# A change to a kernel

A Trainium2 kernel in Tile for eight cores. Each change is traced through the code before it is run; then its result is given, and at the end why.

## The inputs

From the reference program:

~~~python
kernel_name = 'mk_adaln_ffn_d2_seqx_r4_0bfec2'
~~~

The reference program's inputs, by name, type and shape, before any split over the cores:

~~~text
x: bfloat16 [64, 64, 1024]
cond_128: bfloat16 [64, 128]
fside_S_0: bfloat16 [64]
L0_cond_weight: bfloat16 [64, 16, 9]
L0_cond_c_weight: bfloat16 [64, 128]
L0_ffn_base_w: bfloat16 [1024, 1024]
L0_ffn_base_b: bfloat16 [1024]
L0_ffn_A: bfloat16 [64, 1024]
L0_ffn_B: bfloat16 [16, 1024, 64]
L0_ffn_router_w: bfloat16 [16, 1024]
L1_cond_W0: bfloat16 [128, 128]
L1_cond_b0: bfloat16 [128]
L1_cond_W1: bfloat16 [128, 128]
L1_cond_b1: bfloat16 [128]
L1_cond_W2: bfloat16 [128, 8]
L1_cond_b2: bfloat16 [8]
L1_cond_weight: bfloat16 [8, 64, 64, 1]
L1_cond_bias_k: bfloat16 [8, 64]
L1_ffn_base_W: bfloat16 [1024, 1024]
L1_ffn_gate_W: bfloat16 [28, 1024]
L1_ffn_lora_A: bfloat16 [28, 8, 1024]
L1_ffn_lora_B: bfloat16 [28, 1024, 8]
~~~

## The kernel

This version passes the check below.

~~~python
from concourse import bass, mybir
from concourse.masks import make_identity
BF = mybir.dt.bfloat16
F32 = mybir.dt.float32
ALU = mybir.AluOpType
ACT = mybir.ActivationFunctionType
AX = mybir.AxisListType
CORES = ("core_a", "core_b", "hbm")
def input_shard_spec():
    return {
        "x": (CORES, None, None),
        "cond_128": (CORES, None),
        "L0_ffn_base_w": (CORES, None),
        "L0_ffn_A": (CORES, None),
        "L0_ffn_router_w": (CORES, None),
        "L0_ffn_B": (None, CORES, None),
        "L1_ffn_base_W": (CORES, None),
        "L1_ffn_gate_W": (None, CORES),
        "L1_ffn_lora_A": (None, None, CORES),
        "L1_ffn_lora_B": (None, CORES, None),
    }
def kernel(tc, ins, outs):
    nc = tc.nc
    PE = mybir.EngineType.PE
    out = outs[0]
    NT = 4
    with (
        nc.allow_low_precision("bf16 activations"),
        nc.allow_non_contiguous_dma("small strided loads"),
        tc.tile_pool(name="const", bufs=1) as cp,
        tc.tile_pool(name="work", bufs=2) as wp,
        tc.tile_pool(name="acc", bufs=4, space=bass.MemoryType.PSUM) as accp,
        tc.tile_pool(name="tp", bufs=2, space=bass.MemoryType.PSUM) as tpp,
        tc.tile_pool(name="sm", bufs=2, space=bass.MemoryType.PSUM) as smp,
    ):
        def acc():
            return accp.tile([128, 512], F32, tag="acc", name="acc")
        def tpb():
            return tpp.tile([128, 1024], BF, tag="tp", name="tpb")
        def sm():
            return smp.tile([128, 512], F32, tag="sm", name="smp")
        def ct(shape, dt, name):
            return cp.tile(shape, dt, name=name, tag=name)
        xp = [ct([128, 1032], BF, f"xp{t}") for t in range(NT)]
        cw = ct([64, 144], BF, "cw")
        nw = cp.tile([128, 1024], BF, name="nw", tag="n2k", bufs=4)
        nar = cp.tile([10, 1024], BF, name="nar", tag="n2k", bufs=4)
        nB = cp.tile([128, 16, 64], BF, name="nB", tag="n2k", bufs=4)
        nW = cp.tile([128, 1024], BF, name="nW", tag="n2k", bufs=4)
        nla = [ct([112, 128], BF, f"nla{q}") for q in range(2)]
        ng_ = ct([28, 128], BF, "ng")
        nlb = ct([128, 28, 8], BF, "nlb")
        nc.sync.dma_start(out=cw[:], in_=ins["L0_cond_weight"].rearrange("o c k -> o (c k)"))
        nc.scalar.dma_start(out=nw[:], in_=ins["L0_ffn_base_w"][:, :])
        nc.scalar.dma_start(out=nar[0:8, :], in_=ins["L0_ffn_A"][:, :])
        nc.scalar.dma_start(out=nar[8:10, :], in_=ins["L0_ffn_router_w"][:, :])
        xf = ins["x"].rearrange("n c l -> (n c) l")
        for t in range(NT):
            nc.sync.dma_start(out=xp[t][:, 4:1028], in_=xf[t * 128:(t + 1) * 128, :])
        nc.scalar.dma_start(out=nB[:], in_=ins["L0_ffn_B"].rearrange("e o r -> o e r"))
        nc.scalar.dma_start(out=nW[:], in_=ins["L1_ffn_base_W"][:, :])
        la = ins["L1_ffn_lora_A"].rearrange("e r d -> (e r) d")
        for q in range(2):
            nc.sync.dma_start(out=nla[q][:], in_=la[q * 112:(q + 1) * 112, :])
        nc.sync.dma_start(out=ng_[:], in_=ins["L1_ffn_gate_W"][:, :])
        nc.sync.dma_start(out=nlb[:], in_=ins["L1_ffn_lora_B"].rearrange("e o r -> o e r"))
        cnat = ct([8, 128], BF, "cnat")
        ccw = ct([64, 128], BF, "ccw")
        fsb = ct([128, 64], BF, "fsb")
        w0 = ct([128, 128], BF, "w0")
        w1 = ct([128, 128], BF, "w1")
        w2 = ct([128, 8], BF, "w2")
        b0 = ct([128, 1], BF, "b0")
        b1 = ct([128, 1], BF, "b1")
        b2 = ct([8, 8], BF, "b2")
        bk = ct([8, 64], BF, "bk")
        wd = ct([128, 4, 2, 64], BF, "wd")
        bbb = ct([128, 1024], BF, "bbb")
        nc.gpsimd.dma_start(out=cnat[:], in_=ins["cond_128"][:, :])
        nc.gpsimd.dma_start(out=ccw[:], in_=ins["L0_cond_c_weight"][:, :])
        nc.gpsimd.dma_start(out=fsb[:], in_=ins["fside_S_0"][:].partition_broadcast(128))
        nc.gpsimd.dma_start(out=w0[:], in_=ins["L1_cond_W0"][:, :])
        nc.gpsimd.dma_start(out=w1[:], in_=ins["L1_cond_W1"][:, :])
        nc.gpsimd.dma_start(out=w2[:], in_=ins["L1_cond_W2"][:, :])
        nc.gpsimd.dma_start(out=b0[:], in_=ins["L1_cond_b0"][:].unsqueeze(1))
        nc.gpsimd.dma_start(out=b1[:], in_=ins["L1_cond_b1"][:].unsqueeze(1))
        nc.gpsimd.dma_start(out=b2[:], in_=ins["L1_cond_b2"][:].partition_broadcast(8))
        nc.gpsimd.dma_start(out=bk[:], in_=ins["L1_cond_bias_k"][:, :])
        wk = ins["L1_cond_weight"].rearrange("(h k) o i u -> (k o) h (i u)", k=2)
        for d in range(2):
            nc.gpsimd.dma_start(out=wd[:, :, d, :], in_=wk)
        nc.gpsimd.dma_start(out=bbb[:], in_=ins["L0_ffn_base_b"][:].partition_broadcast(128))
        ident = ct([128, 128], BF, "ident")
        make_identity(nc, ident[:])
        for t in range(NT):
            nc.vector.memset(xp[t][:, 0:4], 0.0)
            nc.vector.memset(xp[t][:, 1028:1032], 0.0)
        R = ct([16, 4, 23, 16], BF, "R")
        nc.vector.memset(R[:], 0.0)
        Sx = [cp.tile([128, 8, 130], BF, name=f"Sx{t}", tag="Sx", bufs=4) for t in range(NT)]
        edge = ct([64, 32], BF, "edge")
        xe = ins["x"].rearrange("n (g c) l -> c (n g) l", g=4)
        for q in range(4):
            nc.sync.dma_start(out=edge[16 * q:16 * q + 16, :], in_=xe[:, :, 1020 + q])
        BD = ct([128, 4, 128], BF, "BD")
        nc.vector.memset(BD[:], 0.0)
        W1 = ct([128, 8, 1104], BF, "W1")
        W2 = ct([128, 8, 1024], BF, "W2")
        W3 = ct([128, 8, 1532], BF, "W3")
        S1 = ct([128, 1104], BF, "S1")
        S2 = ct([128, 1024], BF, "S2")
        S3 = ct([128, 1532], BF, "S3")
        OG = [ct([128, 8, 1024], BF, f"OG{t}") for t in range(NT)]
        with tc.collective(
            replica_groups=[list(range(8))],
            shared_outs=[W1[:], W2[:], W3[:], *[o[:] for o in OG]],
            sems=7,
        ) as cc, tc.manual_schedule(engines={PE}):
            pr = tpb()
            cwv = cw[:].rearrange("o (c k) -> o k c", k=9)
            for k in range(9):
                nc.tensor.transpose(pr[0:16, k * 64:(k + 1) * 64], cwv[:, k, :], ident[0:64, 0:64])
            nc.vector.tensor_copy(
                out=R[:, :, 7:16, :].rearrange("c g k o -> c k g o"),
                in_=pr[0:16, 0:576].rearrange("c (k g o) -> c k g o", k=9, g=4),
            )
            T = ct([128, 2, 4, 128], BF, "T")
            for q in range(8):
                for b in range(2):
                    eng = nc.sync if q % 2 == 0 else nc.scalar
                    eng.dma_start(
                        out=T[16 * q:16 * q + 16, b, :, :],
                        in_=R[:, :, 8 * b + q:8 * b + q + 8, :].rearrange("c g u o -> c g (u o)"),
                    )
            p1 = tpb()
            nwv = nw[:].rearrange("o (j p) -> o p j", p=8)
            for p in range(8):
                nc.tensor.transpose(p1[:, p * 128:(p + 1) * 128], nwv[:, 7 - p, :], ident[:])
            S1v = S1[:].rearrange("j (p f) -> j p f", p=8)
            nc.vector.tensor_copy(out=S1v[:, :, 0:128], in_=p1[:].rearrange("j (p f) -> j p f", p=8))
            p1b = tpb()
            narv = nar[:].rearrange("o (j p) -> o p j", p=8)
            for p in range(8):
                nc.tensor.transpose(p1b[:, p * 10:(p + 1) * 10], narv[:, 7 - p, :], ident[0:10, 0:10])
            nc.vector.tensor_copy(out=S1v[:, :, 128:138], in_=p1b[:, 0:80].rearrange("j (p f) -> j p f", p=8))
            i1 = cc.remote_dma_broadcast_einops(W1[:], S1[:], remote_sem=cc.sems[0], repeat="R p f -> S p R f")
            cc.wait_inc(cc.sems[0], i1, acquire=[W1[:]])
            p2 = tpb()
            for c in range(8):
                nc.tensor.transpose(
                    p2[:, c * 128:(c + 1) * 128],
                    nB[:, 2 * c:2 * c + 2, :].rearrange("o e r -> o (e r)"), ident[:])
            nc.scalar.copy(out=S2[:], in_=p2[:])
            i2 = cc.remote_dma_broadcast_einops(W2[:], S2[:], remote_sem=cc.sems[1], repeat="R p f -> S p R f")
            cc.wait_inc(cc.sems[1], i2, acquire=[W2[:]])
            p3 = tpb()
            for c in range(8):
                nc.tensor.transpose(p3[:, c * 128:(c + 1) * 128], nW[:, c * 128:(c + 1) * 128], ident[:])
            nc.scalar.copy(out=S3[:, 0:1024], in_=p3[:])
            p3b = tpb()
            for q in range(2):
                nc.tensor.transpose(p3b[:, q * 112:(q + 1) * 112], nla[q][:], ident[0:112, 0:112])
            nc.tensor.transpose(p3b[:, 224:252], ng_[:], ident[0:28, 0:28])
            nlbv = nlb[:].rearrange("o e r -> o (e r)")
            for q in range(2):
                nc.tensor.transpose(
                    p3b[0:112, 256 + q * 128:256 + (q + 1) * 128], nlbv[:, q * 112:(q + 1) * 112], ident[:])
            nc.vector.memset(S3[96:128, 1276:1532], 0.0)
            nc.vector.tensor_copy(out=S3[:, 1024:1276], in_=p3b[:, 0:252])
            nc.vector.tensor_copy(out=S3[0:112, 1276:1532], in_=p3b[0:112, 256:512])
            i3 = cc.remote_dma_broadcast_einops(W3[:], S3[:], remote_sem=cc.sems[2], repeat="R p f -> S p R f")
            cc.wait_inc(cc.sems[2], i3, acquire=[W3[:]])
            pc = tpb()
            nc.tensor.transpose(pc[:, 0:8], cnat[:], ident[0:8, 0:8])
            nc.tensor.transpose(pc[:, 8:72], ccw[:], ident[0:64, 0:64])
            cT = ct([128, 72], BF, "cT")
            nc.vector.tensor_copy(out=cT[:], in_=pc[:, 0:72])
            cTb = cp.tile([128, 8, 128], BF, name="cTb", tag="bb")
            nc.vector.tensor_copy(out=cTb[:], in_=cT[:, 0:8].unsqueeze(2).broadcast_to([128, 8, 128]))
            px = acc()
            for n in range(8):
                nc.tensor.matmul(px[:, n * 64:(n + 1) * 64], lhsT=cTb[:, n, :], rhs=cT[:, 8:72], start=True, stop=True)
            ctxb = ct([128, 8, 64], F32, "ctxb")
            nc.vector.tensor_tensor(
                out=ctxb[:], in0=px[:].rearrange("p (n o) -> p n o", n=8),
                in1=fsb[:].unsqueeze(1).broadcast_to([128, 8, 64]), op=ALU.add)
            h = cT[:, 0:8]
            for i, (w, b) in enumerate(((w0, b0), (w1, b1))):
                ph = sm()
                nc.tensor.matmul(ph[:, 0:8], lhsT=w[:], rhs=h, start=True, stop=True)
                hT_ = ct([128, 8], BF, f"hmlp{i}")
                nc.scalar.activation(out=hT_[:], in_=ph[:, 0:8], func=ACT.Gelu, bias=b[:])
                h = hT_[:]
            pa = sm()
            nc.tensor.matmul(pa[0:8, 0:8], lhsT=h, rhs=w2[:], start=True, stop=True)
            al = ct([8, 8], F32, "al")
            nc.vector.tensor_tensor(out=al[:], in0=pa[0:8, 0:8], in1=b2[:], op=ALU.add)
            am = ct([8, 1], F32, "am")
            nc.vector.reduce_max(out=am[:], in_=al[:], axis=AX.X)
            nc.vector.tensor_scalar_mul(out=am[:], in0=am[:], scalar1=-1.0)
            ae = ct([8, 8], F32, "ae")
            asum = ct([8, 1], F32, "asum")
            nc.scalar.activation(out=ae[:], in_=al[:], func=ACT.Exp, bias=am[:], accum_out=asum[:])
            nc.vector.reciprocal(out=asum[:], in_=asum[:])
            att = ct([8, 8], BF, "att")
            nc.vector.tensor_scalar_mul(out=att[:], in0=ae[:], scalar1=asum[:])
            pt = tpb()
            nc.tensor.transpose(pt[0:8, 0:8], att[:], ident[0:8, 0:8])
            attT = ct([8, 8], BF, "attT")
            nc.vector.tensor_copy(out=attT[:], in_=pt[0:8, 0:8])
            attTb = cp.tile([8, 8, 128], BF, name="attTb", tag="bb")
            nc.vector.tensor_copy(out=attTb[:], in_=attT[:].unsqueeze(2).broadcast_to([8, 8, 128]))
            pb = acc()
            for n in range(8):
                nc.tensor.matmul(pb[:, n * 64:(n + 1) * 64], lhsT=attTb[:, n, :], rhs=bk[:], start=True, stop=True)
            aggb = ct([128, 8, 64], F32, "aggb")
            nc.vector.tensor_copy(out=aggb[:], in_=pb[:].rearrange("p (n o) -> p n o", n=8))
            sel = ct([8, 4, 2, 64], BF, "sel")
            nc.vector.memset(sel[:], 1.0)
            nc.gpsimd.affine_select(
                out=sel[:], in_=sel[:], compare_op=ALU.is_equal, fill=0.0, base=0,
                pattern=[[-2, 4], [-1, 2], [0, 64]], channel_multiplier=1)
            ps = sm()
            for c in range(4):
                nc.tensor.matmul(ps[:, c * 8:(c + 1) * 8], lhsT=sel[:, c, :, :].rearrange("k h o -> k (h o)"),
                                 rhs=attT[:], start=True, stop=True)
            attb = ct([128, 4, 8], BF, "attb")
            nc.vector.tensor_copy(out=attb[:], in_=ps[:, 0:32].rearrange("p (c n) -> p c n", c=4))
            i64 = ct([128, 64], BF, "i64")
            nc.vector.tensor_tensor(out=i64[:], in0=ident[:, 0:64], in1=ident[:, 64:128], op=ALU.add)
            D = ct([128, 4, 8, 64], BF, "D")
            for c in range(4):
                nc.gpsimd.tensor_tensor(
                    out=D[:, c, :, :], in0=i64[:].unsqueeze(1).broadcast_to([128, 8, 64]),
                    in1=attb[:, c, :].unsqueeze(2).broadcast_to([128, 8, 64]), op=ALU.mult)
            pg = acc()
            for c in range(4):
                nc.tensor.matmul(pg[:], lhsT=wd[:, c, :, :].rearrange("p d i -> p (d i)"),
                                 rhs=D[:, c, :, :].rearrange("p n o -> p (n o)"), start=(c == 0), stop=(c == 3))
            pgv = pg[:].rearrange("p (t n o) -> p t n o", t=4, n=2)
            nc.vector.tensor_copy(out=BD[0:64, :, 0:64], in_=pgv[0:64, :, 0, :])
            nc.vector.tensor_copy(out=BD[64:128, :, 64:128], in_=pgv[64:128, :, 1, :])
            xb = [xp[t][:, 4:1028] for t in range(NT)]
            for t in range(NT):
                nc.vector.tensor_copy(out=Sx[t][0:64, :, 128:129], in_=edge[:, 8 * t:8 * t + 8].unsqueeze(2))
                nc.vector.memset(Sx[t][64:128, :, 128:129], 0.0)
            hT = [ct([128, 8, 128], BF, f"hT{t}") for t in range(NT)]
            def conv_in(t):
                pq = tpb()
                for q in range(8):
                    nc.tensor.transpose(pq[:, q * 128:(q + 1) * 128], xp[t][:, q:q + 1024:8], ident[:])
                nc.gpsimd.tensor_tensor(out=xb[t], in0=xb[t], in1=bbb[:], op=ALU.add)
                xT = wp.tile([128, 8, 8, 16], BF, tag="xT", name="xT")
                pv = pq[:].rearrange("j (q n c) -> j q n c", q=8, n=8)
                xv = xT[:].rearrange("j n q c -> j q n c")
                nc.scalar.copy(out=xv[:, 0:4], in_=pv[:, 0:4])
                nc.vector.tensor_copy(out=xv[:, 4:8], in_=pv[:, 4:8])
                pq2 = tpb()
                for n in range(8):
                    nc.tensor.transpose(
                        pq2[:, n * 128:(n + 1) * 128], xT[:, n, :, :].rearrange("j q c -> j (q c)"), ident[:])
                pv2 = pq2[:].rearrange("p (n j) -> p n j", n=8)
                nc.scalar.copy(out=Sx[t][:, 0:4, 0:128], in_=pv2[:, 0:4, :])
                nc.vector.tensor_copy(out=Sx[t][:, 4:8, 0:128], in_=pv2[:, 4:8, :])
            def conv_mm(t):
                for n in range(2):
                    po = acc()
                    for g in range(4):
                        for b in range(2):
                            nc.tensor.matmul(
                                po[:, g * 128:(g + 1) * 128], lhsT=Sx[t][:, 4 * n + g, b:b + 128],
                                rhs=T[:, b, g, :], start=(b == 0), stop=(b == 1))
                    nc.vector.tensor_tensor(
                        out=hT[t][:, :, n * 64:(n + 1) * 64].rearrange("j p (g o) -> j g p o", g=4),
                        in0=po[:].rearrange("j (g p o) -> j g p o", g=4, p=8),
                        in1=ctxb[:, 2 * t + n, :].rearrange("j (g o) -> j g o", g=4).unsqueeze(2)
                        .broadcast_to([128, 4, 8, 16]),
                        op=ALU.add)
            conv_in(0)
            for t in range(NT):
                if t + 1 < NT:
                    conv_in(t + 1)
                conv_mm(t)
            W1v = W1[:].rearrange("j r (p f) -> j r p f", p=8)
            x1 = [cp.tile([128, 1024], BF, name=f"x1{t}", tag="n2k", bufs=4) for t in range(NT)]
            yT = [ct([128, 8, 128], BF, f"yT{t}") for t in range(2)]
            st = {}
            def topk_gate(lg, n, eps, scale):
                m8 = wp.tile([128, 8], F32, tag="m8", name="m8")
                nc.vector.max(out=m8[:], in_=lg)
                nm = wp.tile([128, 1], F32, tag="nm", name="nm")
                nc.vector.tensor_scalar_mul(out=nm[:], in0=m8[:, 0:1], scalar1=-1.0)
                E = wp.tile([128, n], F32, tag=f"E{n}", name="E")
                Z = wp.tile([128, 1], F32, tag="Z", name="Z")
                Ev = E[:].rearrange("p (a b) -> p a b", b=lg.shape[2]) if len(lg.shape) == 3 else E[:]
                nc.scalar.activation(out=Ev, in_=lg, func=ACT.Exp, bias=nm[:], accum_out=Z[:])
                Em = wp.tile([128, n], F32, tag=f"Em{n}", name="Em")
                s = wp.tile([128, 1], F32, tag="s", name="s")
                Emv = Em[:].rearrange("p (a b) -> p a b", b=lg.shape[2]) if len(lg.shape) == 3 else Em[:]
                nc.vector.scalar_tensor_tensor(
                    out=Emv, in0=lg, scalar=m8[:, 1:2], in1=Ev, op0=ALU.is_ge, op1=ALU.mult, accum_out=s[:])
                if eps:
                    nc.vector.scalar_tensor_tensor(
                        out=s[:], in0=Z[:], scalar=eps, in1=s[:], op0=ALU.mult, op1=ALU.add)
                r = wp.tile([128, 1], F32, tag="r", name="r")
                nc.vector.reciprocal(out=r[:], in_=s[:])
                nc.vector.tensor_scalar_mul(out=r[:], in0=r[:], scalar1=scale)
                return Em, r
            def logits0(t):
                ps0 = sm()
                pv = ps0[:, 0:80].rearrange("p (r f) -> p r f", r=8)
                for p in range(8):
                    nc.tensor.matmul(pv, lhsT=hT[t][:, p, :], rhs=W1v[:, :, p, 128:138],
                                     start=(p == 0), stop=(p == 7))
                Em, r = topk_gate(pv[:, :, 8:10], 16, 1e-6, 0.5)
                hs = wp.tile([128, 64], BF, tag="hs", name="hs")
                nc.vector.tensor_scalar_mul(
                    out=hs[:].rearrange("p (a b) -> p a b", a=8), in0=pv[:, :, 0:8], scalar1=r[:])
                P = wp.tile([128, 16, 64], BF, tag="P", name="P")
                nc.vector.tensor_tensor(
                    out=P[:], in0=hs[:].unsqueeze(1).broadcast_to([128, 16, 64]),
                    in1=Em[:].unsqueeze(2).broadcast_to([128, 16, 64]), op=ALU.mult)
                st["P", t] = P
            def base0(t):
                a = [acc(), acc()]
                st["a", t] = a
                def half(h, ps):
                    av = a[h][:].rearrange("p (r f) -> p r f", r=4)
                    for p in ps:
                        nc.tensor.matmul(av, lhsT=hT[t][:, p, :], rhs=W1v[:, 4 * h:4 * h + 4, p, 0:128],
                                         start=(p == 0), stop=False)
                half(0, range(8))
                half(1, range(4))
                P = st["P", t]
                pp = tpb()
                for c in range(8):
                    nc.tensor.transpose(pp[:, c * 128:(c + 1) * 128],
                                        P[:, 2 * c:2 * c + 2, :].rearrange("p e r -> p (e r)"), ident[:])
                PT = wp.tile([128, 8, 128], BF, tag="PT", name="PT")
                ppv = pp[:].rearrange("p (c m) -> p c m", c=8)
                nc.scalar.copy(out=PT[:, 0:4, :], in_=ppv[:, 0:4, :])
                nc.vector.tensor_copy(out=PT[:, 4:8, :], in_=ppv[:, 4:8, :])
                st["PT", t] = PT
                half(1, range(4, 8))
            def delta0(t):
                a, PT = st["a", t], st["PT", t]
                for h in range(2):
                    av = a[h][:].rearrange("p (r f) -> p r f", r=4)
                    for c in range(8):
                        nc.tensor.matmul(av, lhsT=PT[:, c, :], rhs=W2[:, 4 * h:4 * h + 4, c * 128:(c + 1) * 128],
                                         start=False, stop=(c == 7))
                    nc.vector.tensor_tensor(out=x1[t][:, h * 512:(h + 1) * 512], in0=a[h][:],
                                            in1=xb[t][:, h * 512:(h + 1) * 512], op=ALU.add)
            def cond1(t):
                y = yT[t % 2]
                for h in range(2):
                    py = acc()
                    for c in range(4):
                        d = 4 * h + c
                        nc.tensor.matmul(py[:, c * 128:(c + 1) * 128], lhsT=x1[t][:, d * 128:(d + 1) * 128],
                                         rhs=BD[:, t, :], start=True, stop=True)
                    nc.vector.tensor_tensor(
                        out=y[:, 4 * h:4 * h + 4, :], in0=py[:].rearrange("p (c m) -> p c m", c=4),
                        in1=aggb[:, 2 * t:2 * t + 2, :].rearrange("p n o -> p (n o)").unsqueeze(1)
                        .broadcast_to([128, 4, 128]), op=ALU.add)
            def logits1(t):
                y = yT[t % 2]
                ps1 = sm()
                for c in range(8):
                    nc.tensor.matmul(ps1[:, 0:252], lhsT=y[:, c, :], rhs=W3[:, c, 1024:1276],
                                     start=(c == 0), stop=(c == 7))
                Em, r = topk_gate(ps1[:, 224:252], 28, 0.0, 2.0)
                G = wp.tile([128, 28], F32, tag="G", name="G")
                nc.vector.tensor_scalar_mul(out=G[:], in0=Em[:], scalar1=r[:])
                H = wp.tile([128, 28, 8], BF, tag="H", name="H")
                nc.vector.tensor_tensor(
                    out=H[:], in0=ps1[:, 0:224].rearrange("p (e r) -> p e r", e=28),
                    in1=G[:].unsqueeze(2).broadcast_to([128, 28, 8]), op=ALU.mult)
                st["H", t] = H
            def base1(t):
                y = yT[t % 2]
                H = st["H", t]
                a = [acc(), acc()]
                def half(h):
                    av = a[h][:].rearrange("p (r f) -> p r f", r=4)
                    for c in range(8):
                        nc.tensor.matmul(av, lhsT=y[:, c, :], rhs=W3[:, 4 * h:4 * h + 4, c * 128:(c + 1) * 128],
                                         start=(c == 0), stop=False)
                half(0)
                pp = tpb()
                for q in range(2):
                    nc.tensor.transpose(pp[0:112, q * 128:(q + 1) * 128],
                                        H[:, 14 * q:14 * q + 14, :].rearrange("p e r -> p (e r)"), ident[:])
                HT = wp.tile([112, 2, 128], BF, tag="HT", name="HT")
                nc.scalar.copy(out=HT[:], in_=pp[0:112, 0:256].rearrange("p (q m) -> p q m", q=2))
                half(1)
                ot = wp.tile([128, 1024], BF, tag="ot", name="ot")
                for h in range(2):
                    av = a[h][:].rearrange("p (r f) -> p r f", r=4)
                    for q in range(2):
                        nc.tensor.matmul(
                            av, lhsT=HT[:, q, :],
                            rhs=W3[0:112, 4 * h:4 * h + 4, 1276 + q * 128:1276 + (q + 1) * 128],
                            start=False, stop=(q == 1))
                    nc.vector.tensor_tensor(out=ot[:, h * 512:(h + 1) * 512], in0=a[h][:],
                                            in1=x1[t][:, h * 512:(h + 1) * 512], op=ALU.add)
                og = OG[t]
                inc = cc.remote_dma_broadcast_einops(og[:], ot[:], remote_sem=cc.sems[3 + t],
                                                     repeat="R p f -> S p R f")
                cc.wait_inc(cc.sems[3 + t], inc, acquire=[og[:]])
                ov = out.rearrange("(r t n) c l -> t (n c) r l", r=8, t=NT)
                nc.sync.dma_start(out=ov[t], in_=og[:])
            logits0(0)
            for t in range(NT):
                base0(t)
                if t > 0:
                    logits1(t - 1)
                delta0(t)
                if t + 1 < NT:
                    logits0(t + 1)
                cond1(t)
                if t > 0:
                    base1(t - 1)
            logits1(NT - 1)
            base1(NT - 1)
~~~

## The check

Each version is built for the chip and then run in the instruction-level simulator with its race detector on. The run must end, and the outputs must be finite and agree with the reference within bounds. A version can fail by a data race, a semaphore race, a deadlock, NaN or inf, wrong values, a read of memory that it has not written, or a refusal by the build. The simulator fills memory that was never written with NaN and refuses most reads of bytes that still belong to an earlier tile. Tile gives a tile its slot at its first write; tiles of one tag take their slots in the order in which the code first writes them, while other ready work may be reordered; a deadlock over slots is found when the kernel is built.

## Change 1, to the kernel above

~~~diff
--- before.py
+++ after.py
@@ -29,6 +29,7 @@
         nc.allow_non_contiguous_dma("small strided loads"),
         tc.tile_pool(name="const", bufs=1) as cp,
         tc.tile_pool(name="work", bufs=2) as wp,
+        tc.tile_pool(name="dr", bufs=1, space=bass.MemoryType.DRAM) as dp,
         tc.tile_pool(name="acc", bufs=4, space=bass.MemoryType.PSUM) as accp,
         tc.tile_pool(name="tp", bufs=2, space=bass.MemoryType.PSUM) as tpp,
         tc.tile_pool(name="sm", bufs=2, space=bass.MemoryType.PSUM) as smp,
@@ -41,6 +42,8 @@
             return smp.tile([128, 512], F32, tag="sm", name="smp")
         def ct(shape, dt, name):
             return cp.tile(shape, dt, name=name, tag=name)
+        ident = ct([128, 128], BF, "ident")
+        make_identity(nc, ident[:])
         xp = [ct([128, 1032], BF, f"xp{t}") for t in range(NT)]
         cw = ct([64, 144], BF, "cw")
         nw = cp.tile([128, 1024], BF, name="nw", tag="n2k", bufs=4)
@@ -50,20 +53,6 @@
         nla = [ct([112, 128], BF, f"nla{q}") for q in range(2)]
         ng_ = ct([28, 128], BF, "ng")
         nlb = ct([128, 28, 8], BF, "nlb")
-        nc.sync.dma_start(out=cw[:], in_=ins["L0_cond_weight"].rearrange("o c k -> o (c k)"))
-        nc.scalar.dma_start(out=nw[:], in_=ins["L0_ffn_base_w"][:, :])
-        nc.scalar.dma_start(out=nar[0:8, :], in_=ins["L0_ffn_A"][:, :])
-        nc.scalar.dma_start(out=nar[8:10, :], in_=ins["L0_ffn_router_w"][:, :])
-        xf = ins["x"].rearrange("n c l -> (n c) l")
-        for t in range(NT):
-            nc.sync.dma_start(out=xp[t][:, 4:1028], in_=xf[t * 128:(t + 1) * 128, :])
-        nc.scalar.dma_start(out=nB[:], in_=ins["L0_ffn_B"].rearrange("e o r -> o e r"))
-        nc.scalar.dma_start(out=nW[:], in_=ins["L1_ffn_base_W"][:, :])
-        la = ins["L1_ffn_lora_A"].rearrange("e r d -> (e r) d")
-        for q in range(2):
-            nc.sync.dma_start(out=nla[q][:], in_=la[q * 112:(q + 1) * 112, :])
-        nc.sync.dma_start(out=ng_[:], in_=ins["L1_ffn_gate_W"][:, :])
-        nc.sync.dma_start(out=nlb[:], in_=ins["L1_ffn_lora_B"].rearrange("e o r -> o e r"))
         cnat = ct([8, 128], BF, "cnat")
         ccw = ct([64, 128], BF, "ccw")
         fsb = ct([128, 64], BF, "fsb")
@@ -74,36 +63,60 @@
         b1 = ct([128, 1], BF, "b1")
         b2 = ct([8, 8], BF, "b2")
         bk = ct([8, 64], BF, "bk")
-        wd = ct([128, 4, 2, 64], BF, "wd")
+        wd = ct([128, 4, 64], BF, "wd")
+        wd2 = ct([128, 4, 2, 64], BF, "wd2")
         bbb = ct([128, 1024], BF, "bbb")
+        edge = ct([64, 32], BF, "edge")
+        R = ct([16, 4, 23, 16], BF, "R")
+        T = ct([128, 4, 2, 128], BF, "T")
+        Rd = dp.tile([16, 4, 23 * 16], BF, name="Rd", tag="Rd")
+        xf = ins["x"].rearrange("n c l -> (n c) l")
+        la = ins["L1_ffn_lora_A"].rearrange("e r d -> (e r) d")
+        xe = ins["x"].rearrange("n (g c) l -> c (n g) l", g=4)
+        def ldx(t):
+            nc.sync.dma_start(out=xp[t][:, 4:1028], in_=xf[t * 128:(t + 1) * 128, :])
+        nc.sync.dma_start(out=cw[:], in_=ins["L0_cond_weight"].rearrange("o c k -> o (c k)"))
+        nc.scalar.dma_start(out=nw[:], in_=ins["L0_ffn_base_w"][:, :])
+        ldx(0)
+        nc.scalar.dma_start(out=nar[0:8, :], in_=ins["L0_ffn_A"][:, :])
+        nc.scalar.dma_start(out=nar[8:10, :], in_=ins["L0_ffn_router_w"][:, :])
+        ldx(1)
         nc.gpsimd.dma_start(out=cnat[:], in_=ins["cond_128"][:, :])
         nc.gpsimd.dma_start(out=ccw[:], in_=ins["L0_cond_c_weight"][:, :])
         nc.gpsimd.dma_start(out=fsb[:], in_=ins["fside_S_0"][:].partition_broadcast(128))
-        nc.gpsimd.dma_start(out=w0[:], in_=ins["L1_cond_W0"][:, :])
-        nc.gpsimd.dma_start(out=w1[:], in_=ins["L1_cond_W1"][:, :])
-        nc.gpsimd.dma_start(out=w2[:], in_=ins["L1_cond_W2"][:, :])
-        nc.gpsimd.dma_start(out=b0[:], in_=ins["L1_cond_b0"][:].unsqueeze(1))
-        nc.gpsimd.dma_start(out=b1[:], in_=ins["L1_cond_b1"][:].unsqueeze(1))
-        nc.gpsimd.dma_start(out=b2[:], in_=ins["L1_cond_b2"][:].partition_broadcast(8))
-        nc.gpsimd.dma_start(out=bk[:], in_=ins["L1_cond_bias_k"][:, :])
-        wk = ins["L1_cond_weight"].rearrange("(h k) o i u -> (k o) h (i u)", k=2)
-        for d in range(2):
-            nc.gpsimd.dma_start(out=wd[:, :, d, :], in_=wk)
-        nc.gpsimd.dma_start(out=bbb[:], in_=ins["L0_ffn_base_b"][:].partition_broadcast(128))
-        ident = ct([128, 128], BF, "ident")
-        make_identity(nc, ident[:])
+        for q in range(4):
+            nc.gpsimd.dma_start(out=edge[16 * q:16 * q + 16, :], in_=xe[:, :, 1020 + q])
+        nc.vector.memset(R[:], 0.0)
         for t in range(NT):
             nc.vector.memset(xp[t][:, 0:4], 0.0)
             nc.vector.memset(xp[t][:, 1028:1032], 0.0)
-        R = ct([16, 4, 23, 16], BF, "R")
-        nc.vector.memset(R[:], 0.0)
         Sx = [cp.tile([128, 8, 130], BF, name=f"Sx{t}", tag="Sx", bufs=4) for t in range(NT)]
-        edge = ct([64, 32], BF, "edge")
-        xe = ins["x"].rearrange("n (g c) l -> c (n g) l", g=4)
-        for q in range(4):
-            nc.sync.dma_start(out=edge[16 * q:16 * q + 16, :], in_=xe[:, :, 1020 + q])
         BD = ct([128, 4, 128], BF, "BD")
         nc.vector.memset(BD[:], 0.0)
+        sel = ct([8, 4, 2, 64], BF, "sel")
+        nc.vector.memset(sel[:], 1.0)
+        nc.gpsimd.affine_select(
+            out=sel[:], in_=sel[:], compare_op=ALU.is_equal, fill=0.0, base=0,
+            pattern=[[-2, 4], [-1, 2], [0, 64]], channel_multiplier=1)
+        def late_loads():
+            ldx(2)
+            ldx(3)
+            nc.scalar.dma_start(out=nB[:], in_=ins["L0_ffn_B"].rearrange("e o r -> o e r"))
+            nc.sync.dma_start(out=w0[:], in_=ins["L1_cond_W0"][:, :])
+            nc.sync.dma_start(out=w1[:], in_=ins["L1_cond_W1"][:, :])
+            nc.sync.dma_start(out=w2[:], in_=ins["L1_cond_W2"][:, :])
+            nc.sync.dma_start(out=b0[:], in_=ins["L1_cond_b0"][:].unsqueeze(1))
+            nc.sync.dma_start(out=b1[:], in_=ins["L1_cond_b1"][:].unsqueeze(1))
+            nc.sync.dma_start(out=b2[:], in_=ins["L1_cond_b2"][:].partition_broadcast(8))
+            nc.sync.dma_start(out=bk[:], in_=ins["L1_cond_bias_k"][:, :])
+            nc.sync.dma_start(out=bbb[:], in_=ins["L0_ffn_base_b"][:].partition_broadcast(128))
+            wk = ins["L1_cond_weight"].rearrange("(h k) o i u -> (k o) h (i u)", k=2)
+            nc.sync.dma_start(out=wd[:], in_=wk)
+            nc.sync.dma_start(out=nW[:], in_=ins["L1_ffn_base_W"][:, :])
+            for q in range(2):
+                nc.sync.dma_start(out=nla[q][:], in_=la[q * 112:(q + 1) * 112, :])
+            nc.sync.dma_start(out=ng_[:], in_=ins["L1_ffn_gate_W"][:, :])
+            nc.sync.dma_start(out=nlb[:], in_=ins["L1_ffn_lora_B"].rearrange("e o r -> o e r"))
         W1 = ct([128, 8, 1104], BF, "W1")
         W2 = ct([128, 8, 1024], BF, "W2")
         W3 = ct([128, 8, 1532], BF, "W3")
@@ -124,20 +137,18 @@
                 out=R[:, :, 7:16, :].rearrange("c g k o -> c k g o"),
                 in_=pr[0:16, 0:576].rearrange("c (k g o) -> c k g o", k=9, g=4),
             )
-            T = ct([128, 2, 4, 128], BF, "T")
-            for q in range(8):
-                for b in range(2):
-                    eng = nc.sync if q % 2 == 0 else nc.scalar
-                    eng.dma_start(
-                        out=T[16 * q:16 * q + 16, b, :, :],
-                        in_=R[:, :, 8 * b + q:8 * b + q + 8, :].rearrange("c g u o -> c g (u o)"),
-                    )
+            nc.sync.dma_start(out=Rd[:, :, :], in_=R[:].rearrange("c g u o -> c g (u o)"))
+            Rap = Rd[:, :, :]
+            Tsrc = bass.AP(Rap.tensor, Rap.offset, [[16, 8], [4 * 368, 16], [368, 4], [1, 256]])
+            nc.sync.dma_start(out=T[:].rearrange("(q c) g b f -> q c g (b f)", q=8), in_=Tsrc)
             p1 = tpb()
             nwv = nw[:].rearrange("o (j p) -> o p j", p=8)
             for p in range(8):
                 nc.tensor.transpose(p1[:, p * 128:(p + 1) * 128], nwv[:, 7 - p, :], ident[:])
             S1v = S1[:].rearrange("j (p f) -> j p f", p=8)
-            nc.vector.tensor_copy(out=S1v[:, :, 0:128], in_=p1[:].rearrange("j (p f) -> j p f", p=8))
+            p1v = p1[:].rearrange("j (p f) -> j p f", p=8)
+            nc.scalar.copy(out=S1v[:, 0:4, 0:128], in_=p1v[:, 0:4])
+            nc.vector.tensor_copy(out=S1v[:, 4:8, 0:128], in_=p1v[:, 4:8])
             p1b = tpb()
             narv = nar[:].rearrange("o (j p) -> o p j", p=8)
             for p in range(8):
@@ -145,116 +156,132 @@
             nc.vector.tensor_copy(out=S1v[:, :, 128:138], in_=p1b[:, 0:80].rearrange("j (p f) -> j p f", p=8))
             i1 = cc.remote_dma_broadcast_einops(W1[:], S1[:], remote_sem=cc.sems[0], repeat="R p f -> S p R f")
             cc.wait_inc(cc.sems[0], i1, acquire=[W1[:]])
-            p2 = tpb()
-            for c in range(8):
-                nc.tensor.transpose(
-                    p2[:, c * 128:(c + 1) * 128],
-                    nB[:, 2 * c:2 * c + 2, :].rearrange("o e r -> o (e r)"), ident[:])
-            nc.scalar.copy(out=S2[:], in_=p2[:])
-            i2 = cc.remote_dma_broadcast_einops(W2[:], S2[:], remote_sem=cc.sems[1], repeat="R p f -> S p R f")
-            cc.wait_inc(cc.sems[1], i2, acquire=[W2[:]])
-            p3 = tpb()
-            for c in range(8):
-                nc.tensor.transpose(p3[:, c * 128:(c + 1) * 128], nW[:, c * 128:(c + 1) * 128], ident[:])
-            nc.scalar.copy(out=S3[:, 0:1024], in_=p3[:])
-            p3b = tpb()
-            for q in range(2):
-                nc.tensor.transpose(p3b[:, q * 112:(q + 1) * 112], nla[q][:], ident[0:112, 0:112])
-            nc.tensor.transpose(p3b[:, 224:252], ng_[:], ident[0:28, 0:28])
-            nlbv = nlb[:].rearrange("o e r -> o (e r)")
-            for q in range(2):
-                nc.tensor.transpose(
-                    p3b[0:112, 256 + q * 128:256 + (q + 1) * 128], nlbv[:, q * 112:(q + 1) * 112], ident[:])
-            nc.vector.memset(S3[96:128, 1276:1532], 0.0)
-            nc.vector.tensor_copy(out=S3[:, 1024:1276], in_=p3b[:, 0:252])
-            nc.vector.tensor_copy(out=S3[0:112, 1276:1532], in_=p3b[0:112, 256:512])
-            i3 = cc.remote_dma_broadcast_einops(W3[:], S3[:], remote_sem=cc.sems[2], repeat="R p f -> S p R f")
-            cc.wait_inc(cc.sems[2], i3, acquire=[W3[:]])
-            pc = tpb()
-            nc.tensor.transpose(pc[:, 0:8], cnat[:], ident[0:8, 0:8])
-            nc.tensor.transpose(pc[:, 8:72], ccw[:], ident[0:64, 0:64])
+            late_loads()
+            def shard2():
+                p2 = tpb()
+                for c in range(8):
+                    nc.tensor.transpose(
+                        p2[:, c * 128:(c + 1) * 128],
+                        nB[:, 2 * c:2 * c + 2, :].rearrange("o e r -> o (e r)"), ident[:])
+                nc.scalar.copy(out=S2[:, 0:512], in_=p2[:, 0:512])
+                nc.vector.tensor_copy(out=S2[:, 512:1024], in_=p2[:, 512:1024])
+                i2 = cc.remote_dma_broadcast_einops(W2[:], S2[:], remote_sem=cc.sems[1], repeat="R p f -> S p R f")
+                cc.wait_inc(cc.sems[1], i2, acquire=[W2[:]])
+            def shard3():
+                p3 = tpb()
+                for c in range(8):
+                    nc.tensor.transpose(p3[:, c * 128:(c + 1) * 128], nW[:, c * 128:(c + 1) * 128], ident[:])
+                nc.scalar.copy(out=S3[:, 0:512], in_=p3[:, 0:512])
+                nc.vector.tensor_copy(out=S3[:, 512:1024], in_=p3[:, 512:1024])
+                p3b = tpb()
+                for q in range(2):
+                    nc.tensor.transpose(p3b[:, q * 112:(q + 1) * 112], nla[q][:], ident[0:112, 0:112])
+                nc.tensor.transpose(p3b[:, 224:252], ng_[:], ident[0:28, 0:28])
+                nlbv = nlb[:].rearrange("o e r -> o (e r)")
+                for q in range(2):
+                    nc.tensor.transpose(
+                        p3b[0:112, 256 + q * 128:256 + (q + 1) * 128], nlbv[:, q * 112:(q + 1) * 112], ident[:])
+                nc.vector.memset(S3[96:128, 1276:1532], 0.0)
+                nc.vector.tensor_copy(out=S3[:, 1024:1276], in_=p3b[:, 0:252])
+                nc.scalar.copy(out=S3[0:112, 1276:1532], in_=p3b[0:112, 256:512])
+                i3 = cc.remote_dma_broadcast_einops(W3[:], S3[:], remote_sem=cc.sems[2], repeat="R p f -> S p R f")
+                cc.wait_inc(cc.sems[2], i3, acquire=[W3[:]])
             cT = ct([128, 72], BF, "cT")
-            nc.vector.tensor_copy(out=cT[:], in_=pc[:, 0:72])
-            cTb = cp.tile([128, 8, 128], BF, name="cTb", tag="bb")
-            nc.vector.tensor_copy(out=cTb[:], in_=cT[:, 0:8].unsqueeze(2).broadcast_to([128, 8, 128]))
-            px = acc()
-            for n in range(8):
-                nc.tensor.matmul(px[:, n * 64:(n + 1) * 64], lhsT=cTb[:, n, :], rhs=cT[:, 8:72], start=True, stop=True)
             ctxb = ct([128, 8, 64], F32, "ctxb")
-            nc.vector.tensor_tensor(
-                out=ctxb[:], in0=px[:].rearrange("p (n o) -> p n o", n=8),
-                in1=fsb[:].unsqueeze(1).broadcast_to([128, 8, 64]), op=ALU.add)
-            h = cT[:, 0:8]
-            for i, (w, b) in enumerate(((w0, b0), (w1, b1))):
+            def ctx():
+                pc = tpb()
+                nc.tensor.transpose(pc[:, 0:8], cnat[:], ident[0:8, 0:8])
+                nc.tensor.transpose(pc[:, 8:72], ccw[:], ident[0:64, 0:64])
+                nc.vector.tensor_copy(out=cT[:], in_=pc[:, 0:72])
+                cTb = cp.tile([128, 8, 128], BF, name="cTb", tag="bb")
+                nc.vector.tensor_copy(out=cTb[:], in_=cT[:, 0:8].unsqueeze(2).broadcast_to([128, 8, 128]))
+                px = acc()
+                st["px"] = px
+                st["cTb"] = cTb
+            def ctx2():
+                px, cTb = st["px"], st["cTb"]
+                for n in range(8):
+                    nc.tensor.matmul(px[:, n * 64:(n + 1) * 64], lhsT=cTb[:, n, :], rhs=cT[:, 8:72], start=True, stop=True)
+                nc.vector.tensor_tensor(
+                    out=ctxb[:], in0=px[:].rearrange("p (n o) -> p n o", n=8),
+                    in1=fsb[:].unsqueeze(1).broadcast_to([128, 8, 64]), op=ALU.add)
+            st = {}
+            def mlp(i):
+                w, b = ((w0, b0), (w1, b1))[i]
+                h = cT[:, 0:8] if i == 0 else st["h"]
                 ph = sm()
                 nc.tensor.matmul(ph[:, 0:8], lhsT=w[:], rhs=h, start=True, stop=True)
                 hT_ = ct([128, 8], BF, f"hmlp{i}")
                 nc.scalar.activation(out=hT_[:], in_=ph[:, 0:8], func=ACT.Gelu, bias=b[:])
-                h = hT_[:]
-            pa = sm()
-            nc.tensor.matmul(pa[0:8, 0:8], lhsT=h, rhs=w2[:], start=True, stop=True)
-            al = ct([8, 8], F32, "al")
-            nc.vector.tensor_tensor(out=al[:], in0=pa[0:8, 0:8], in1=b2[:], op=ALU.add)
-            am = ct([8, 1], F32, "am")
-            nc.vector.reduce_max(out=am[:], in_=al[:], axis=AX.X)
-            nc.vector.tensor_scalar_mul(out=am[:], in0=am[:], scalar1=-1.0)
-            ae = ct([8, 8], F32, "ae")
-            asum = ct([8, 1], F32, "asum")
-            nc.scalar.activation(out=ae[:], in_=al[:], func=ACT.Exp, bias=am[:], accum_out=asum[:])
-            nc.vector.reciprocal(out=asum[:], in_=asum[:])
-            att = ct([8, 8], BF, "att")
-            nc.vector.tensor_scalar_mul(out=att[:], in0=ae[:], scalar1=asum[:])
-            pt = tpb()
-            nc.tensor.transpose(pt[0:8, 0:8], att[:], ident[0:8, 0:8])
+                st["h"] = hT_[:]
+            def att_soft():
+                pa = sm()
+                nc.tensor.matmul(pa[0:8, 0:8], lhsT=st["h"], rhs=w2[:], start=True, stop=True)
+                al = ct([8, 8], F32, "al")
+                nc.vector.tensor_tensor(out=al[:], in0=pa[0:8, 0:8], in1=b2[:], op=ALU.add)
+                am = ct([8, 1], F32, "am")
+                nc.vector.reduce_max(out=am[:], in_=al[:], axis=AX.X)
+                nc.vector.tensor_scalar_mul(out=am[:], in0=am[:], scalar1=-1.0)
+                ae = ct([8, 8], F32, "ae")
+                asum = ct([8, 1], F32, "asum")
+                nc.scalar.activation(out=ae[:], in_=al[:], func=ACT.Exp, bias=am[:], accum_out=asum[:])
+                nc.vector.reciprocal(out=asum[:], in_=asum[:])
+                att = ct([8, 8], BF, "att")
+                nc.vector.tensor_scalar_mul(out=att[:], in0=ae[:], scalar1=asum[:])
+                st["att"] = att
+            aggb = ct([128, 8, 64], F32, "aggb")
             attT = ct([8, 8], BF, "attT")
-            nc.vector.tensor_copy(out=attT[:], in_=pt[0:8, 0:8])
-            attTb = cp.tile([8, 8, 128], BF, name="attTb", tag="bb")
-            nc.vector.tensor_copy(out=attTb[:], in_=attT[:].unsqueeze(2).broadcast_to([8, 8, 128]))
-            pb = acc()
-            for n in range(8):
-                nc.tensor.matmul(pb[:, n * 64:(n + 1) * 64], lhsT=attTb[:, n, :], rhs=bk[:], start=True, stop=True)
-            aggb = ct([128, 8, 64], F32, "aggb")
-            nc.vector.tensor_copy(out=aggb[:], in_=pb[:].rearrange("p (n o) -> p n o", n=8))
-            sel = ct([8, 4, 2, 64], BF, "sel")
-            nc.vector.memset(sel[:], 1.0)
-            nc.gpsimd.affine_select(
-                out=sel[:], in_=sel[:], compare_op=ALU.is_equal, fill=0.0, base=0,
-                pattern=[[-2, 4], [-1, 2], [0, 64]], channel_multiplier=1)
-            ps = sm()
-            for c in range(4):
-                nc.tensor.matmul(ps[:, c * 8:(c + 1) * 8], lhsT=sel[:, c, :, :].rearrange("k h o -> k (h o)"),
-                                 rhs=attT[:], start=True, stop=True)
-            attb = ct([128, 4, 8], BF, "attb")
-            nc.vector.tensor_copy(out=attb[:], in_=ps[:, 0:32].rearrange("p (c n) -> p c n", c=4))
-            i64 = ct([128, 64], BF, "i64")
-            nc.vector.tensor_tensor(out=i64[:], in0=ident[:, 0:64], in1=ident[:, 64:128], op=ALU.add)
+            def att_t():
+                pt = tpb()
+                nc.tensor.transpose(pt[0:8, 0:8], st["att"][:], ident[0:8, 0:8])
+                nc.vector.tensor_copy(out=attT[:], in_=pt[0:8, 0:8])
+                attTb = cp.tile([8, 8, 128], BF, name="attTb", tag="bb")
+                nc.vector.tensor_copy(out=attTb[:], in_=attT[:].unsqueeze(2).broadcast_to([8, 8, 128]))
+                st["attTb"] = attTb
             D = ct([128, 4, 8, 64], BF, "D")
-            for c in range(4):
-                nc.gpsimd.tensor_tensor(
-                    out=D[:, c, :, :], in0=i64[:].unsqueeze(1).broadcast_to([128, 8, 64]),
-                    in1=attb[:, c, :].unsqueeze(2).broadcast_to([128, 8, 64]), op=ALU.mult)
-            pg = acc()
-            for c in range(4):
-                nc.tensor.matmul(pg[:], lhsT=wd[:, c, :, :].rearrange("p d i -> p (d i)"),
-                                 rhs=D[:, c, :, :].rearrange("p n o -> p (n o)"), start=(c == 0), stop=(c == 3))
-            pgv = pg[:].rearrange("p (t n o) -> p t n o", t=4, n=2)
-            nc.vector.tensor_copy(out=BD[0:64, :, 0:64], in_=pgv[0:64, :, 0, :])
-            nc.vector.tensor_copy(out=BD[64:128, :, 64:128], in_=pgv[64:128, :, 1, :])
+            def att_b():
+                pb = acc()
+                for n in range(8):
+                    nc.tensor.matmul(pb[:, n * 64:(n + 1) * 64], lhsT=st["attTb"][:, n, :], rhs=bk[:], start=True, stop=True)
+                nc.scalar.copy(out=aggb[:], in_=pb[:].rearrange("p (n o) -> p n o", n=8))
+                ps = sm()
+                for c in range(4):
+                    nc.tensor.matmul(ps[:, c * 8:(c + 1) * 8], lhsT=sel[:, c, :, :].rearrange("k h o -> k (h o)"),
+                                     rhs=attT[:], start=True, stop=True)
+                attb = ct([128, 4, 8], BF, "attb")
+                nc.vector.tensor_copy(out=attb[:], in_=ps[:, 0:32].rearrange("p (c n) -> p c n", c=4))
+                i64 = ct([128, 64], BF, "i64")
+                nc.vector.tensor_tensor(out=i64[:], in0=ident[:, 0:64], in1=ident[:, 64:128], op=ALU.add)
+                nc.gpsimd.tensor_copy(out=wd2[:], in_=wd[:].unsqueeze(2).broadcast_to([128, 4, 2, 64]))
+                for c in range(4):
+                    nc.gpsimd.tensor_tensor(
+                        out=D[:, c, :, :], in0=i64[:].unsqueeze(1).broadcast_to([128, 8, 64]),
+                        in1=attb[:, c, :].unsqueeze(2).broadcast_to([128, 8, 64]), op=ALU.mult)
+            def mix_w():
+                pg = acc()
+                for c in range(4):
+                    nc.tensor.matmul(pg[:], lhsT=wd2[:, c, :, :].rearrange("p d i -> p (d i)"),
+                                     rhs=D[:, c, :, :].rearrange("p n o -> p (n o)"), start=(c == 0), stop=(c == 3))
+                pgv = pg[:].rearrange("p (t n o) -> p t n o", t=4, n=2)
+                nc.vector.tensor_copy(out=BD[0:64, :, 0:64], in_=pgv[0:64, :, 0, :])
+                nc.scalar.copy(out=BD[64:128, :, 64:128], in_=pgv[64:128, :, 1, :])
             xb = [xp[t][:, 4:1028] for t in range(NT)]
             for t in range(NT):
                 nc.vector.tensor_copy(out=Sx[t][0:64, :, 128:129], in_=edge[:, 8 * t:8 * t + 8].unsqueeze(2))
                 nc.vector.memset(Sx[t][64:128, :, 128:129], 0.0)
             hT = [ct([128, 8, 128], BF, f"hT{t}") for t in range(NT)]
-            def conv_in(t):
+            def conv_a(t):
                 pq = tpb()
                 for q in range(8):
                     nc.tensor.transpose(pq[:, q * 128:(q + 1) * 128], xp[t][:, q:q + 1024:8], ident[:])
-                nc.gpsimd.tensor_tensor(out=xb[t], in0=xb[t], in1=bbb[:], op=ALU.add)
                 xT = wp.tile([128, 8, 8, 16], BF, tag="xT", name="xT")
                 pv = pq[:].rearrange("j (q n c) -> j q n c", q=8, n=8)
                 xv = xT[:].rearrange("j n q c -> j q n c")
-                nc.scalar.copy(out=xv[:, 0:4], in_=pv[:, 0:4])
-                nc.vector.tensor_copy(out=xv[:, 4:8], in_=pv[:, 4:8])
+                nc.scalar.copy(out=xv[:, :, 0:4], in_=pv[:, :, 0:4])
+                nc.vector.tensor_copy(out=xv[:, :, 4:8], in_=pv[:, :, 4:8])
+                st["xT", t] = xT
+            def conv_b(t):
+                xT = st["xT", t]
                 pq2 = tpb()
                 for n in range(8):
                     nc.tensor.transpose(
@@ -269,22 +296,34 @@
                         for b in range(2):
                             nc.tensor.matmul(
                                 po[:, g * 128:(g + 1) * 128], lhsT=Sx[t][:, 4 * n + g, b:b + 128],
-                                rhs=T[:, b, g, :], start=(b == 0), stop=(b == 1))
+                                rhs=T[:, g, b, :], start=(b == 0), stop=(b == 1))
                     nc.vector.tensor_tensor(
                         out=hT[t][:, :, n * 64:(n + 1) * 64].rearrange("j p (g o) -> j g p o", g=4),
                         in0=po[:].rearrange("j (g p o) -> j g p o", g=4, p=8),
                         in1=ctxb[:, 2 * t + n, :].rearrange("j (g o) -> j g o", g=4).unsqueeze(2)
                         .broadcast_to([128, 4, 8, 16]),
                         op=ALU.add)
-            conv_in(0)
+            conv_a(0)
+            conv_a(1)
+            conv_b(0)
+            ctx()
+            conv_b(1)
+            ctx2()
+            conv_a(2)
+            shard2()
+            conv_b(2)
+            conv_a(3)
+            conv_mm(0)
+            conv_b(3)
+            conv_mm(1)
+            shard3()
+            conv_mm(2)
+            conv_mm(3)
             for t in range(NT):
-                if t + 1 < NT:
-                    conv_in(t + 1)
-                conv_mm(t)
+                nc.gpsimd.tensor_tensor(out=xb[t], in0=xb[t], in1=bbb[:], op=ALU.add)
             W1v = W1[:].rearrange("j r (p f) -> j r p f", p=8)
             x1 = [cp.tile([128, 1024], BF, name=f"x1{t}", tag="n2k", bufs=4) for t in range(NT)]
             yT = [ct([128, 8, 128], BF, f"yT{t}") for t in range(2)]
-            st = {}
             def topk_gate(lg, n, eps, scale):
                 m8 = wp.tile([128, 8], F32, tag="m8", name="m8")
                 nc.vector.max(out=m8[:], in_=lg)
@@ -330,6 +369,8 @@
                         nc.tensor.matmul(av, lhsT=hT[t][:, p, :], rhs=W1v[:, 4 * h:4 * h + 4, p, 0:128],
                                          start=(p == 0), stop=False)
                 half(0, range(8))
+                if t == 0:
+                    mlp(1)
                 half(1, range(4))
                 P = st["P", t]
                 pp = tpb()
@@ -346,6 +387,8 @@
                 a, PT = st["a", t], st["PT", t]
                 for h in range(2):
                     av = a[h][:].rearrange("p (r f) -> p r f", r=4)
+                    if t == 0 and h == 1:
+                        att_t()
                     for c in range(8):
                         nc.tensor.matmul(av, lhsT=PT[:, c, :], rhs=W2[:, 4 * h:4 * h + 4, c * 128:(c + 1) * 128],
                                          start=False, stop=(c == 7))
@@ -411,13 +454,19 @@
                 ov = out.rearrange("(r t n) c l -> t (n c) r l", r=8, t=NT)
                 nc.sync.dma_start(out=ov[t], in_=og[:])
             logits0(0)
+            mlp(0)
             for t in range(NT):
                 base0(t)
+                if t == 0:
+                    att_soft()
                 if t > 0:
                     logits1(t - 1)
                 delta0(t)
                 if t + 1 < NT:
                     logits0(t + 1)
+                if t == 0:
+                    att_b()
+                    mix_w()
                 cond1(t)
                 if t > 0:
                     base1(t - 1)
~~~

### Trace

1. Hunks in order.
- A DRAM pool `dr` with bufs=1 is added.
- `ident` moves to the front.
- The loads are cut out, then reissued in a new order; `late_loads()` is called after the W1 broadcast.
- `wd` becomes [128,4,64], and `wd2` [128,4,2,64] is new.
- `T` becomes [128,4,2,128], and `Rd` [16,4,368] is a DRAM tile. The 16 SBUF copies become one store and one load through a hand-built pattern.
- `sel` is built early, and several PSUM evacuations are split over ScalarE and VectorE.
- The setup becomes functions (`shard2`, `shard3`, `ctx`, `ctx2`, `mlp`, `att_*`, `mix_w`) placed between conv and FFN stages.
- `conv_in` splits into `conv_a` and `conv_b`, `conv_mm` reads `T[:, g, b, :]`, and the `bbb` add moves after all the convs.

2. Does the new T hold the same numbers? Before, `T[16q+c, b, g, :] = R[c, g, 8b+q .. 8b+q+8, :]`. `Tsrc` is `[[16, 8], [4 * 368, 16], [368, 4], [1, 256]]`. For q=0 it takes u=0..15; the first 128 elements are b=0 (u 0..7), the rest b=1 (u 8..15). For q=3 it starts at 48, so u=3..18. For q=7 it starts at 112 and ends at 112+256=368, exactly the row end. The last address is 15*1472+3*368+368=23552=16*4*368, in bounds. `rhs=T[:, g, b, :]` matches the new layout.

3. Is the SBUF side of that DMA addressable? `T[:].rearrange("(q c) g b f -> q c g (b f)", q=8)` steps 16 partitions in dim 0 and one partition in dim 1. The Trainium skill on DMA warns that a non-leading SBUF dim stepping whole partitions builds but mis-addresses. The two dims do merge to one step-1 run of 128 partitions, and g with (b f) merges to 1024 contiguous elements. Whether the builder emits the merged form is not visible. This stays a risk, not a finding.

4. Is Rd's read ordered after its write? Both go on sync, and queue order alone is not enough: the skill says two DMAs on one queue need a semaphore wait between them. `Tsrc` uses `Rap.tensor` and `Rap.offset`, so it names the tile's own tensor, on which the dependency tracking works. R is fully written first: `memset(R[:])`, then the copy into u 7..15.

5. PE order and tp slots (2): pr, p1, p1b, pq(0), pq(1), pq2(0), pc, pq2(1), pq(2), p2, pq2(2), pq(3), pq2(3), p3, p3b. Each is evacuated by ScalarE or VectorE into a buffer that needs no later PE work. xT has 2 slots: xT(2) is written after `conv_b(1)` is issued, and its slot was last read by `conv_b(0)`. xT(3) takes the slot read by `conv_b(1)`, which is earlier on PE. No cycle.

6. Acc slots (4): `ctx` takes px but writes it only in `ctx2`, before any po. At t=0 there are two for `a`, then pb, pg and py. `a[0]` and `a[1]` are released by the adds in `delta0(0)`, whose matmuls precede pb on PE. At t=1 there are two `a`, two py, two base1 accumulators, each pair drained before its slots return. sm: ps0(0), ph0, ph1, pa, then ps0(1). ph1 needs the slot of ps0(0) or ph0, whose readers are VectorE and ScalarE ops. This closes.

7. Tag `bb` (1 slot): cTb's last reader is `ctx2`; attTb is written in `att_t`, called in `delta0(0)`. n2k: nw, nar, nB, nW are read by the S1 transposes, `shard2` and `shard3`, all issued before x1[0] is first written. No stale read.

8. Are names defined before use? `st = {}` follows the body of `ctx` but precedes its call. mlp(0) writes `st["h"]`, mlp(1) runs inside base0(0), then att_soft, att_t in delta0(0) at h==1, att_b, mix_w, cond1(0). BD and aggb are ready before cond1. `att_t` between the h=0 and h=1 groups writes a tp bank, so the has_written bits of `a[1]` are untouched.

9. `xv[:, :, 0:4]` and `pv[:, :, 0:4]` both slice n in (j q n c), and the two halves cover all n. `wd2` is copied on GpSimd from `wd`, SBUF to SBUF, which is legal. The `bbb` add comes after all raw-x transposes and before delta0 reads xb. W2 and W3 arrive before their reads through `acquire`. The split copies that read one PSUM bank from two engines (p1, p2 and pg among them) are serialised by the bank tracker.

10. Space, since wd+wd2 is 512+1024=1536 B against 1024 before. Per partition, padded to 32 B:
- OG 65536, W1 17664, W2 16384, W3 24512, S1 2208, S2 2048, S3 3072: 131424.
- xp 4×2080, Sx 4×2080, n2k 8192, hT 8192: 33024, running 164448.
- D 4096, yT 4096, R 2944: 175584.
- T, bbb, bb, ctxb, aggb at 2048 each: 185824.
- BD, sel, wd2 3072, wd 512: 189408.
- nla 512, nlb 448, cw 288: 190656.
- ng, cnat, ccw, w0, w1, ident 1536: 192192.
- cT 160; fsb, bk, i64 384; edge, attb 128: 192864.
- w2, b0, b1, b2 128; hmlp 64; al, am, ae, asum, att 160; attT 32: 193248.
- work, two slots each: xT 2048, P 2048, PT 2048, ot 2048, HT 512, H 448, hs 128, G 128, E16 and Em16 128, E28 and Em28 256, five small ones 160: 9952, doubled 19904.
Total 213152 B.

11. The Trainium skill's SBUF page gives 224 KiB less 16 KiB of descriptor scratch, about 208 KiB, taken here as 212992 B. The new total is 160 B over. The earlier kernel came to 212640, 352 B under, consistent with it building. Without the 32 B padding the sum drops by about 620 B to 212532 and would fit, so the finding rests on the padding.

12. Weighing. The dataflow, slots and values hold, leaving two concerns: the partition-split destination in step 3, and the space sum. The space overrun comes first, at build time and on every schedule, if padding and limit are as stated. The margin is thin, so a pass remains quite possible. The forecast is a refusal by the build for lack of SBUF space.

Verdict before the run: the build refuses it (chance of passing: 42 in 100).

### Result

The version was refused by the build.

~~~text
ValueError: Not enough space for pool "work" with 19.4375 kb per partition, max_allocated=0 in MemoryType.SB. There was 19.125 kb per partition left
Pool allocated at kernel.py:36
~~~

## Trying a fix

Step 11 found this overrun. Pool `work` wants 19.4375 kb, or 19904 B, as step 10 counted; 19.125 kb, or 19584 B, was left. The shortfall is 320 B, not 160 B. The added `wd2` costs 1024 B against the 512 B that `wd` lost.

~~~diff
--- before.py
+++ after.py
@@ -65,8 +65,8 @@
         bk = ct([8, 64], BF, "bk")
         wd = ct([128, 4, 64], BF, "wd")
-        wd2 = ct([128, 4, 2, 64], BF, "wd2")
         bbb = ct([128, 1024], BF, "bbb")
         edge = ct([64, 32], BF, "edge")
         R = ct([16, 4, 23, 16], BF, "R")
+        wd2 = cp.tile([128, 4, 2, 64], BF, name="wd2", tag="R")
         T = ct([128, 4, 2, 128], BF, "T")
         Rd = dp.tile([16, 4, 23 * 16], BF, name="Rd", tag="Rd")
~~~

`wd2` takes 1024 B inside the 2944 B slot of `R`, so the build gains 1024 B against 320 B missing. `R` is written first and last read by the store into `Rd`; `wd2` is first written in `att_b`, much later, and waits for that store. No cycle follows, because the store needs nothing from `att_b`. The open risk is step 3, the destination of `T` split over partitions, which the refusal hid. Chance of passing: 73 in 100.

The patched version read memory that it had not written, or went out of bounds.

~~~text
concourse.bass_interp.WorkerFailure: Worker process crashed during simulation: 1 (exit code 1), 2 (exit code 1), 3 (exit code 1), 4 (exit code 1), 5 (exit code 1), 6 (exit code 1), 7 (exit code 1), 8 (exit code 1)
Worker 1 raised ValueError: T_144: access pattern [[16384, 8], [256, 64], [1, 256]] at element offset 0, with 2-byte elements, spans bytes [0, 32768) of each partition, counted from the tensor's first byte there, but the tensor's bytes there are [0, 2048). On trn2 a run past the end does not wrap into the next partition: it lands on whatever is allocated after the tensor in the same one. Keep the access inside the tensor, or allocate one tensor that covers the whole range
(The other workers' errors are in this exception's `raised`, and on stderr.)
~~~

### A second try, on top of the first

The first try's cause was right: the space refusal is gone, and the destination risk of step 3 now shows. Worker 1 names `T_144` with pattern [[16384, 8], [256, 64], [1, 256]]. One row of `T` holds 4*2*128 = 1024 elements, or 2048 B. Dim 0 steps 16384 = 16 rows for `q`. The 16 partitions of `c`, step 1024, and the 4 groups of `g`, step 256, merged into 64 steps of 256. Only dim 0 moves between partitions, so 64*256 elements of 2 B run to byte 32768 in one partition. The line with `rearrange("(q c) g b f -> q c g (b f)", q=8)` from change 1 set this off. A repair can leave `c` as dim 0: one load per `q`, from columns 16q to 16q+256 of `Rd`. Plain slices also serve the source.

~~~diff
--- before.py
+++ after.py
@@ -139,7 +139,8 @@
             )
             nc.sync.dma_start(out=Rd[:, :, :], in_=R[:].rearrange("c g u o -> c g (u o)"))
-            Rap = Rd[:, :, :]
-            Tsrc = bass.AP(Rap.tensor, Rap.offset, [[16, 8], [4 * 368, 16], [368, 4], [1, 256]])
-            nc.sync.dma_start(out=T[:].rearrange("(q c) g b f -> q c g (b f)", q=8), in_=Tsrc)
+            for q in range(8):
+                nc.sync.dma_start(
+                    out=T[16 * q:16 * q + 16, :, :, :].rearrange("c g b f -> c g (b f)"),
+                    in_=Rd[:, :, 16 * q:16 * q + 256])
             p1 = tpb()
             nwv = nw[:].rearrange("o (j p) -> o p j", p=8)
~~~

Each load now steps one row of `T` in dim 0 over 16 partitions and covers exactly 1024 elements per partition, so nothing passes byte 2048. At q=7 the source ends at 112+256 = 368, the row end of `Rd`. The eight loads together fill all 128 partitions without overlap. Space is unchanged. The remaining risk is a later fault that the early stop hid, among the reordered stages or in the slot shared by `R` and `wd2`. Chance of passing: 82 in 100.

The patched version passed the check.

The run confirms that both messages are gone and the values agree; the patched version was not run on a chip. The patch cures both faults. `wd2` now waits for the store of `R`. This wait is new, since the copy into `wd2` reads only `wd` and not `attb`. The readers of `wd2`, the matmuls of `mix_w`, stand behind the conv matmuls on the tensor queue in any case, and those need `T` and so that store. The single load of `T` is given up for eight, half the original's 16 copies. No run tested the eight loads without the shared slot.

## Why change 1 failed

The first rule is that each tag in an SBUF pool whose tiles are placed without `offset=` holds its own slots, sized to its largest tile and padded to 32 B, for the whole pool; it comes from the pool's allocation. On the message's figures the kernel before the change had 192 B to spare, which the net 512 B of `wd` and `wd2` used up. The printed constants sum to 193248 B; 208 KiB less that is 160 B more than was reported, and no printed line explains those 160 B.

The second rule is that an SBUF operand takes its partitions from dim 0 alone, and later steps stay inside the partition. It comes from the Trainium skill on DMA engines and on SBUF. Before the change each copy wrote `T[16 * q:16 * q + 16, b, :, :]`, with the 16 partitions in dim 0.

On a chip. The build refuses this version, so no program exists and nothing reaches a chip.

The trace in hindsight. The forecast was right. Step 10 decided it: its 1536 B against 1024 B for `wd` and `wd2` hold, and its work total is the message's to the byte. Its grand total of 213152 B is 160 B short of what the message implies under a limit of 208 KiB. Step 11 is false in its margins: "The new total is 160 B over" should be 320 B, and "352 B under" should be 192 B. The padding doubt is settled, since the padded work sum is the one the message prints. Step 3's risk was a real second fault, which the first run's refusal hid. Its hope that the two partition dims merge into one run of 128 was false: dim 0 stayed at 8, and the 16 partitions merged with the groups instead. Step 12's "The dataflow, slots and values hold" was therefore too wide. The patched version slices `Rd` directly, so step 4's question about tracking through `bass.AP` no longer arises.

To carry over. When a change adds an on-chip copy of a tile to a kernel whose SBUF is nearly full, sum every tag with its padding and treat a margin of a few hundred bytes as unsafe. See whether the copy could take the slot of a tile already dead by then. Keep all partitions of an SBUF operand in dim 0, and do not count on split dims being merged back.
